# A change to a kernel

A Trainium2 kernel in raw Bass. Each change is traced through the code before it is run; then its result is given, and at the end why.

## The inputs

From the reference program:

~~~python
kernel_name = 'mk_conv_seq_d4_conv_nchw1024_r4_b827c9'
~~~

The reference program's inputs, by name, type and shape:

~~~text
x: float32 [1, 256, 32, 32]
L0_conv_mask: float32 [1, 4, 8, 8]
L0_conv_w1: float32 [64, 64, 1, 1]
L0_conv_w2: float32 [64, 16, 3, 3]
L0_conv_w3: float32 [256, 16, 1, 1]
L1_conv_w1: float32 [64, 256, 1, 1]
L1_conv_gn1_scale: float32 [64]
L1_conv_gn1_bias: float32 [64]
L1_conv_w_off: float32 [27, 64, 3, 3]
L1_conv_b_off: float32 [27]
L1_conv_w2: float32 [64, 64, 3, 3]
L1_conv_gn2_scale: float32 [64]
L1_conv_gn2_bias: float32 [64]
L1_conv_w3: float32 [256, 64, 1, 1]
L1_conv_gn3_scale: float32 [256]
L1_conv_gn3_bias: float32 [256]
L2_conv_w1: float32 [64, 256, 1, 1]
L2_conv_b1: float32 [64]
L2_conv_w_off: float32 [18, 64, 3, 3]
L2_conv_b_off: float32 [18]
L2_conv_w2: float32 [64, 64, 3, 3]
L2_conv_b2: float32 [64]
L2_conv_w3: float32 [256, 64, 1, 1]
L2_conv_b3: float32 [256]
L3_conv_theta_w: float32 [16, 256]
L3_conv_theta_b: float32 [16]
L3_conv_phi_w: float32 [16, 256]
L3_conv_phi_b: float32 [16]
L3_conv_g_w: float32 [16, 256]
L3_conv_g_b: float32 [16]
L3_conv_w_w: float32 [256, 16]
L3_conv_w_b: float32 [256]
L3_conv_bn_gamma: float32 [256]
L3_conv_bn_beta: float32 [256]
~~~

## The kernel

This version passes the check below. Parts that the changes do not touch are left out, as marked.

~~~python
from contextlib import ExitStack
import concourse.bass as bass
from concourse import mybir
F32 = mybir.dt.float32
F32R = mybir.dt.float32r
I32 = mybir.dt.int32
ALU = mybir.AluOpType
ACT = mybir.ActivationFunctionType
P = 128
C = 256
CT = C // P
H = W = 32
N = H * W
HALF = N // 2
TILES = N // P
ROWS = P // W
HID = 64
TAPS = 9
# ... lines 19 to 25 left out
IDLE = [13, 6, 14, 4, 12, 8, 10, 2, 6, 2, 0, 0, 3, 3, 1, 1]
# ... lines 27 to 30 left out
TAP_ENDS = [[sum(BESIDE[:u + 1]) >= n * TILES for u in range(UNITS)].index(True) for n in (1, 2)]
# ... lines 32 to 40 left out
D = 16
EPS = 1e-5
# ... lines 43 to 45 left out
PICK = 3 * GTAPS
RING = 5
FIRST = [("w1c", CT * G0), ("w1m", CT * GROUPS0), ("mask", 64), ("w2c", TAPS * G0),
         ("w2m", GROUPS0), ("w3c", HID), ("w3m", GROUPS0), ("ident", P)]
SECOND = [("g2", P), ("g8", P), ("own", 1 + TILES), ("sel", 3 * DENSE), ("ramp", 2 * W), ("pick", PICK),
          ("b1w1", CT * HID), ("b1off", (TAPS + 1) * OM), ("b1w2", PAIRS * HID), ("b1wd", DENSE * HID), ("b1w3", C),
# ... lines 52 to 67 stand in the diff
VS_AT = TILES // 2 * HID
B_FIRST = [4, 6]
B_C3 = 4
def width(fields):
    return sum(n for _, n in fields)
def conv_chain(nc, x_in, first_in, second_in, wb_in, out):
    with ExitStack() as ctx:
        def sb(name, shape, dt=F32):
            return ctx.enter_context(nc.sbuf_tensor(name, shape, dt))
        def sem(name):
            return ctx.enter_context(nc.semaphore(name))
        x0 = sb("x0", [P, CT, N])
        x1 = sb("x1", [P, CT, N])
        x2 = sb("x2", [P, CT, N])
        x3 = x1
        yo = x0
        first = sb("first", [P, width(FIRST)])
        second = sb("second", [P, width(SECOND)])
        fld = {}
        for tile, fields in ((first, FIRST), (second, SECOND)):
            at = 0
            for name, n in fields:
                fld[name] = tile[:, at:at + n]
                at += n
        ident = fld["ident"]
        mask_x = sb("mask_x", [P, 8, W])
        mask = sb("mask", [P, N])
# ... lines 95 to 97 left out
        feat = sb("feat", [P, HALF + W])
# ... lines 99 to 101 left out
        aux_own = sb("aux", [P, N], F32R)
        aux = aux_own[HID:HID + 4]
        om_sb = sb("om_sb", [2 * SLOT, N])
        om_split = sb("om_split", [P, N], F32R)
        m0 = sb("m0", [P, N])
        hid = 3 * [sb("hid", [P, HALF])]
# ... lines 108 to 123 left out
        V = sb("V", [P, TILES, 2, HID])
        V2 = sb("V2", [P, TILES, HID])
        VS = sb("VS", [P, DENSE, HID])
        near_x = sb("near_x", [P, N])
        w2bd = (near_x[:, 0:TAPS * HID]
                .rearrange("p (t g o) -> p t g o", t=TAPS, g=GROUPS0))
        hat_x = sb("hat_x", [P, DENSE, N])
        mod_x = m0
        pos_y = sb("pos_y", [P, 2, N])
        S_own = sb("S", [P, N])
        S = [S_own[:], x0[:, 0, :], x0[:, 1, :], mask[:]]
        sT = sb("sT", [P, 2, PAIRS, P])
        st = sb("st", [P, CT, 2, 6])
        mv = sb("mv", [P, CT, 2])
        gm = sb("gm", [P, CT, 2])
        var = sb("var", [P, CT])
        rstd = sb("rstd", [P, CT])
        sc = sb("sc", [P, CT])
        nb = sb("nb", [P, CT])
# ... lines 143 to 153 stand in the diff
        s_first, s_second, s_wb = sem("s_first"), sem("s_second"), sem("s_wb")
        s_x = [sem(f"s_x{t}") for t in range(CT)]
        s_zero = sem("s_zero")
        s_const = sem("s_const")
        s_wbd = sem("s_wbd")
        s_masked = sem("s_masked")
# ... lines 160 to 172 left out
        s_hid = [sem(f"s_hid{b}") for b in range(3)]
        s_c3 = [sem(f"s_c3_{b}") for b in range(3)]
        s_t = [sem(f"s_t{b}") for b in range(3)]
        s_xa = [sem(f"s_xa{b}") for b in range(3)]
        s_xd = [sem(f"s_xd{b}") for b in range(3)]
        s_mv = sem("s_mv")
        s_gm = sem("s_gm")
        s_var = sem("s_var")
# ... lines 181 to 198 left out
        s_free = [sem(f"s_free{h}") for h in range(2)]
        s_nx = sem("s_nx")
        s_hx = sem("s_hx")
        s_hxm = sem("s_hxm")
        s_ny = sem("s_ny")
        s_S = sem("s_S")
# ... lines 205 to 214 stand in the diff
        block = ctx.enter_context(nc.Block())
        def half(ap, h):
# ... lines 217 to 222 stand in the diff
            return ap.rearrange("p (y x) -> p y x", x=W)
        def quarter(m, h):
            return ps[:, B_C3 + 2 * m + h, :]
        def chunks_at(u):
            return range(sum(BESIDE[:u]), sum(BESIDE[:u + 1]))
        def prepared_at(u, b):
            return [(i, axis) for i in range(DENSE) for axis in AXES
                    if axis < 3 - b and PREPARE[i][axis] == u]
        def pixels_om(h):
            return ps[:, B_OM + h, 0:TILES // 2 * PICK].rearrange("p (t o) -> p t o", o=PICK)
        def places(h):
# ... lines 234 to 240 stand in the diff
            return fills.index((b, PREPARE[i][axis], AXES.index(axis), i))
        def fill_bank(b, i, axis, h):
            return B_FIRST[axis] + h if i == 0 and axis < 2 else B_FILL[h]
        def fill_before(b, i, axis):
            n = fill(b, i, axis)
            if i == 0 and axis < 2:
# ... lines 247 to 251 left out
        def table_rows(tab, part):
            rows = tab.rearrange("r s e -> (r s) e").rearrange("(t p) e -> p t e", p=P)
            return rows[:, part * TILES // 2:(part + 1) * TILES // 2, :]
        def table_source(part):
            return (feat_t[:, part * TILES // 2:(part + 1) * TILES // 2]
                    .rearrange("p t s e -> p t (s e)"))
        @block.sync
        def _(sp):
# ... lines 260 to 266 stand in the diff
                sp.wait_ge(s_ftD, b + 1)
                sp.dma_start(table_rows(table[b], 1), table_source(1)).then_inc(s_tab[b], 16)
            for h, m in OUT_QUARTERS:
                sp.wait_ge(s_yo[m], h + 1)
                sp.dma_start(half(out[m], h), half(yo[:, m, :], h)).then_inc(s_out, 16)
            sp.wait_ge(s_out, 16 * len(QUARTERS))
        @block.gpsimd
        def _(pool):
            pool.memset(zeros[:], 0.0).then_inc(s_zero, 1)
            pool.memset(split[:].bitcast(F32), 0.0).then_inc(s_const, 1)
            for b in range(2):
# ... lines 278 to 284 stand in the diff
                                   ALU.pow).then_inc(s_pow, 1)
            def gathers(b):
                pool.wait_ge(s_tab[b], 32)
                for t in range(TILES):
                    done = b * TILES + t
                    if t % (TILES // 2) == 0:
# ... lines 291 to 306 left out
        def _(dve):
            steps = [0]
            bias_steps = [0]
            def then(ins):
                steps[0] += 1
                ins.then_inc(s_d, 1)
                dve.wait_ge(s_d, steps[0])
            def channel_stats(p, m, parts):
                for i in range(m):
                    then(dve.bn_aggr(mv[0:p, i, :], st[0:p, i, 0:parts, :].rearrange("p a b -> p (a b)")))
                for i in range(m):
                    ins = dve.scalar_tensor_tensor(out=mv[0:p, i, 1:2], in0=mv[0:p, i, 0:1],
                                                   scalar=mv[0:p, i, 0:1], in1=mv[0:p, i, 1:2],
                                                   op0=ALU.mult, op1=ALU.add)
                    ins.then_inc(s_mv, 1) if i == m - 1 else then(ins)
            def scale_bias(norm, p, m, mean, gamma, beta):
                then(dve.tensor_scalar(nb[0:p, 0:m], mean, -1.0, None, ALU.mult))
                dve.wait_ge(s_pow, norm)
                then(dve.tensor_tensor(sc[0:p, 0:m], rstd[0:p, 0:m], gamma, ALU.mult))
                for i in range(m):
                    dve.scalar_tensor_tensor(out=nb[0:p, i:i + 1], in0=nb[0:p, i:i + 1],
                                             scalar=sc[0:p, i:i + 1], in1=beta[:, i:i + 1],
                                             op0=ALU.mult, op1=ALU.add).then_inc(s_sb, 1)
                bias_steps[0] += m
                dve.wait_ge(s_sb, bias_steps[0])
            def group_norm(norm, p, m, gamma, beta):
# ... lines 333 to 339 left out
                dve.tensor_scalar(var[0:p, 0:m], var[0:p, 0:m], -1.0, EPS, ALU.mult,
                                  ALU.add).then_inc(s_var, 1)
                scale_bias(norm, p, m, gm[0:p, 0:m, 0], gamma, beta)
            def split_image(b, image):
                low, high = slice(0, HID), slice(HID, P)
                dve.tensor_copy(split[low, half_rows(0), 1:1 + W],
                                as_rows(image[low, 0:HALF])).then_inc(s_hi[b], 1)
                dve.wait_ge(s_hi[b], 1)
                dve.tensor_tensor(split[high, half_rows(0), 1:1 + W], as_rows(image[low, 0:HALF]),
                                  split[low, half_rows(0), 1:1 + W].bitcast(F32),
                                  ALU.subtract).then_inc(s_lo[b], 1)
                dve.wait_ge(s_hi_up[b], 1)
                dve.tensor_tensor(split[low, half_rows(1), 1:1 + W], as_rows(image[high, 0:HALF]),
                                  split[high, half_rows(1), 1:1 + W].bitcast(F32),
                                  ALU.subtract).then_inc(s_lo[b], 1)
# ... lines 355 to 357 left out
            dve.tensor_tensor(w1bd[:], w1c[:, :, None, :].to_broadcast([P, CT, GROUPS0, G0]),
                              w1m[:, :, :, None].to_broadcast([P, CT, GROUPS0, G0]),
                              ALU.mult).then_inc(s_wbd, 1)
# ... lines 361 to 371 left out
            dve.tensor_tensor(w2s[:, :, 1], w2, w2s[:, :, 0].bitcast(F32),
                              ALU.subtract).then_inc(s_wbd, 1)
            dve.tensor_tensor(w3bd[:], fld["w3c"][:, None, :].to_broadcast([P, GROUPS0, HID]),
                              fld["w3m"][:, :, None].to_broadcast([P, GROUPS0, HID]),
                              ALU.mult).then_inc(s_wbd, 1)
            dve.wait_ge(s_const, 6)
            dve.wait_ge(s_c1[0], 1)
            then(dve.tensor_tensor(m0[:, 0:HALF], ps[:, B_C1, :], mask[:, 0:HALF], ALU.mult))
            dve.scalar_tensor_tensor(out=m0[:, 0:HALF], in0=m0[:, 0:HALF], scalar=0.0,
                                     in1=mask[:, 0:HALF], op0=ALU.max, op1=ALU.mult).then_inc(s_masked, 1)
# ... lines 382 to 384 left out
            dve.tensor_copy(sel[:].rearrange("p d a q -> p (d a) q"),
                            fld["sel"][:, :, None].to_broadcast([P, 3 * DENSE, P])).then_inc(s_sel, 1)
            dve.tensor_tensor(as_rows(aux), fld["ramp"][HID:HID + 4, None, 0:W].to_broadcast([4, H, W]),
                              fld["ramp"][HID:HID + 4, W:2 * W, None].to_broadcast([4, H, W]),
                              ALU.add).then_inc(s_aux, 1)
            def offset_operands(b):
                w = fld[f"b{b + 1}off"].rearrange("p (t o) -> p t o", o=OM)
                then(dve.tensor_copy(offw[b][:, :, 0, 0:OM], w))
                dve.tensor_tensor(offw[b][:, :, 1, 0:OM], w, offw[b][:, :, 0, 0:OM].bitcast(F32),
                                  ALU.subtract).then_inc(s_offw, 1)
            offset_operands(0)
            for h in range(2):
# ... lines 397 to 399 left out
                dve.scalar_tensor_tensor(out=hid[0][side(h)], in0=m0[side(h), 0:HALF], scalar=0.0,
                                         in1=mask[side(h), 0:HALF], op0=ALU.max,
                                         op1=ALU.mult).then_inc(s_hid[0], 1)
            for q, (h, m) in enumerate(QUARTERS):
                if h:
                    dve.wait_ge(s_c3[0], q + 1)
                    dve.tensor_scalar(half(x1[:, m, :], h), quarter(m, h), 0.0, None,
                                      ALU.max).then_inc(s_xd[0], 1)
            offset_operands(1)
            def weigh(b):
                dve.wait_ge(s_V, 2 * b + 2)
                dve.tensor_scalar(V2[:].rearrange("p (h t) e -> p h (t e)", h=2),
                                  ps[:, B_V2:B_V2 + 2, 0:TILES // 2 * HID], -1.0, None,
                                  ALU.mult).then_inc(s_weigh, 1)
                dve.tensor_copy(VS[:].rearrange("p d e -> p (d e)"),
                                ps[:, B_V2, VS_AT:VS_AT + DENSE * HID]).then_inc(s_weigh, 1)
                dve.tensor_scalar(V[:].rearrange("p t d e -> p (t d e)"),
                                  ps[:, B_V:B_V + 2, :].rearrange("p h n -> p (h n)"), -1.0, None,
                                  ALU.mult).then_inc(s_weigh, 1)
            def sampling(b):
# ... lines 420 to 422 left out
                dve.tensor_reduce(feat_sum[:], feat[:, 0:HALF].rearrange("p (t q) -> p q t", q=P),
                                  mybir.AxisListType.X, ALU.add).then_inc(s_fsum, 1)
                if b:
                    dve.wait_ge(s_w4, 1)
                def indices(h):
                    n = slice(h * NP // 2, (h + 1) * NP // 2)
                    tiles = slice(h * TILES // 2, (h + 1) * TILES // 2)
# ... lines 430 to 436 left out
                    dve.scalar_tensor_tensor(out=idx[b][:, n].rearrange("p (t k) -> p t k", k=GTAPS),
                                             in0=low[:, tiles, 0:GTAPS], scalar=MAGIC,
                                             in1=row_y[:, n].rearrange("p (t k) -> p t k", k=GTAPS),
                                             op0=ALU.subtract, op1=ALU.add).then_inc(s_idx, 1)
                def low_parts(h):
                    dve.wait_ge(s_omhi, 2 * b + h + 1)
                    dve.tensor_tensor(half(om_split[2 * SLOT:], h), half(om_sb, h),
                                      half(om_split[0:2 * SLOT], h).bitcast(F32),
                                      ALU.subtract).then_inc(s_omlo, 1)
# ... lines 446 to 449 left out
                for h in range(2):
                    tiles = slice(h * TILES // 2, (h + 1) * TILES // 2)
                    dve.scalar_tensor_tensor(out=dist[:, tiles], in0=low[:, tiles], scalar=MAGIC,
                                             in1=places(h), op0=ALU.subtract,
                                             op1=ALU.subtract).then_inc(s_dist, 1)
# ... lines 455 to 464 left out
                dve.tensor_tensor(
                    w4, hx.rearrange("p r n -> p n r")[:, :, :, None].to_broadcast([P, NP, 2, 2]),
                    hy.rearrange("p r n -> p n r")[:, :, None, :].to_broadcast([P, NP, 2, 2]),
                    ALU.mult).then_inc(s_w4, 1)
                dve.wait_ge(s_w4, b + 1)
            def modulate(i):
# ... lines 471 to 473 left out
                dve.tensor_tensor(hat_x[:, i], hat_x[:, i], mod_x[:], ALU.mult).then_inc(s_hxm, 1)
                dve.wait_ge(s_hxm, i + 1)
            def taps_and_corners(b):
                def product(c):
# ... lines 478 to 486 left out
                    dve.scalar_tensor_tensor(out=S[cd % SRING], in0=near(cd), scalar=1.0,
                                             in1=hat_x[:, c // TILES], op0=ALU.min,
                                             op1=ALU.mult).then_inc(s_S, 1)
                for u in range(UNITS):
# ... lines 491 to 498 left out
                    dve.tensor_tensor(
# ... lines 500 to 502 left out
                        .to_broadcast([P, k1 - k0, CORNERS, HID]), ALU.mult).then_inc(s_gw, 1)
# ... lines 504 to 506 left out
                    dve.tensor_tensor(GA[:, :, k0:k1], GW[:, 0:2, k0:k1], GW[:, 2:4, k0:k1],
                                      ALU.add).then_inc(s_ga, 1)
# ... lines 509 to 513 left out
                    dve.tensor_tensor(GS[:, t % 2, k0:k1], GA[:, 0, k0:k1], GA[:, 1, k0:k1],
                                      ALU.add).then_inc(s_gs, 1)
            dve.wait_ge(s_c1[1], 1)
            then(dve.bn_stats(st[:, 0, 0, :], ps[:, B_C1, :]))
            channel_stats(P, 1, 1)
            group_norm(1, P, 1, fld["gn1s"], fld["gn1b"])
# ... lines 520 to 524 left out
            then(dve.bn_stats(st[:, 0, 0, :], ps[:, B_C1, :]))
            channel_stats(P, 1, 1)
            group_norm(2, P, 1, fld["gn2s"], fld["gn2b"])
            for q, (h, m) in enumerate(QUARTERS):
                dve.wait_ge(s_c3[1], q + 1)
                then(dve.bn_stats(st[:, m, h, :], quarter(m, h)))
            channel_stats(P, CT, 2)
            group_norm(3, P, CT, fld["gn3s"], fld["gn3b"])
            for h, m in QUARTERS:
                dve.scalar_tensor_tensor(out=half(x2[:, m, :], h), in0=quarter(m, h),
                                         scalar=sc[:, m:m + 1], in1=half(x1[:, m, :], h),
                                         op0=ALU.mult, op1=ALU.add).then_inc(s_t[1], 1)
            dve.wait_ge(s_pad[2], 1)
# ... lines 538 to 566 stand in the diff
                                         op0=ALU.mult, op1=ALU.add).then_inc(s_finD, 1)
                dve.wait_ge(s_finA, h + 1)
                dve.tensor_tensor(half(yo[:, 0, :], h), half(yo[:, 0, :], h), half(x3[:, 0, :], h),
                                  ALU.add).then_inc(s_yo[0], 1)
        @block.scalar
        def _(act):
            act.dma_start(x0[:, 0, :], x_in[0]).then_inc(s_x[0], 16)
            act.wait_ge(s_zero, 1)
            act.activation(warm[:], zeros[0:H, 0:1], ACT.Sigmoid)
            act.wait_ge(s_const, 1)
            act.wait_ge(s_masked, 1)
            act.activation(split[HID:P, half_rows(1), 1:1 + W], as_rows(m0[HID:P, 0:HALF]),
                           ACT.Copy).then_inc(s_hi_up[0], 1)
            for h in range(2):
                act.wait_ge(s_c2[0], h + 1)
                act.activation(m0[side(h), 0:HALF], ps[side(1 - h), B_OM + h, :], ACT.Copy).then_inc(s_low, 1)
            for q, (h, m) in enumerate(QUARTERS):
                if not h:
                    act.wait_ge(s_c3[0], q + 1)
                    act.activation(half(x1[:, m, :], h), quarter(m, h), ACT.Relu).then_inc(s_xa[0], 1)
            def features(b, scale, bias):
                act.wait_ge(s_c1[b], 1)
                act.activation(feat[:, 0:HALF], ps[:, B_C1, :], ACT.Relu,
                               scale=1.0 if scale is None else scale[:, 0:1],
                               bias=bias[:, 0:1]).then_inc(s_pad[b], 1)
                act.activation(feat[0:HID, HALF:], ps[HID:P, B_C1, 0:W], ACT.Relu,
                               scale=1.0 if scale is None else scale[HID:P, 0:1],
                               bias=bias[HID:P, 0:1]).then_inc(s_pad[b], 1)
                act.wait_ge(s_pad[b], 1)
                act.activation(split[HID:P, half_rows(1), 1:1 + W], as_rows(feat[HID:P, 0:HALF]),
                               ACT.Copy).then_inc(s_hi_up[b], 1)
            def sampling(b):
                act.wait_ge(s_tr, 2 * b + 1)
                act.activation(feat_t[:, 0:TILES // 2].rearrange("p j s e -> p (j s e)"), ps[:, B_FT[0], :],
                               ACT.Copy).then_inc(s_ftA, 1)
                for h in range(2):
                    act.wait_ge(s_omc, 2 * b + h + 1)
                    act.activation(half(om_sb, h), ps[0:2 * SLOT, B_OFF + h, :],
                                   ACT.Copy).then_inc(s_omA, 1)
                    act.wait_ge(s_omA, 2 * b + h + 1)
                    act.activation(half(om_split[0:2 * SLOT], h), half(om_sb, h),
                                   ACT.Copy).then_inc(s_omhi, 1)
            def pixel_hats(b):
# ... lines 610 to 614 left out
                for r in range(2):
                    act.activation(absd[:, r].rearrange("p a (t k) -> p t a k", k=GTAPS),
                                   dist[:].rearrange("p t (a k) -> p t a k", k=GTAPS),
                                   ACT.Abs, bias=float(r)).then_inc(s_abs, 1)
                act.wait_ge(s_abs, 2 * b + 2)
                act.activation(hat[:], absd[:], ACT.Relu, scale=-1.0, bias=1.0).then_inc(s_hat, 1)
            def distance_x(b, i):
# ... lines 622 to 625 left out
                for h in range(2):
                    act.wait_ge(s_full[h], n + 1)
                    act.activation(half(near_x, h), ps[:, fill_bank(b, i, 0, h), :], ACT.Abs,
                                   bias=fld["own"][:, 0:1]).then_inc(s_free[h], 1)
            def hats_x(b, i):
# ... lines 631 to 634 left out
                act.activation(hat_x[:, i], near_x[:], ACT.Relu, scale=-1.0, bias=1.0).then_inc(s_hx, 1)
            def prepare_modulation(b, i):
# ... lines 637 to 639 left out
                for h in range(2):
                    act.wait_ge(s_full[h], n + 1)
                    act.activation(half(mod_x, h), ps[:, fill_bank(b, i, 2, h), :],
                                   ACT.Sigmoid).then_inc(s_free[h], 1)
            def prepare_y(b, i):
# ... lines 645 to 648 left out
                for h in range(2):
                    act.wait_ge(s_full[h], n + 1)
                    act.activation(half(pos_y[:, done % 2], h), ps[:, fill_bank(b, i, 1, h), :],
                                   ACT.Copy).then_inc(s_free[h], 1)
# ... lines 653 to 661 left out
            def chunk(b, c):
# ... lines 663 to 666 left out
                        act.wait_ge(s_free[h], fill(b, i, 1) + 1)
                if cd >= NRING:
                    act.wait_ge(s_S, cd - NRING + 1)
                act.activation(near(cd), pos_y[:, (b * DENSE + i) % 2], ACT.Abs,
                               bias=fld["own"][:, 1 + t:2 + t]).then_inc(s_ny, 1)
            def hidden(h):
# ... lines 673 to 685 stand in the diff
                hats_x(b, 0)
                if b == 0:
                    prepare_modulation(b, 0)
                prepare_y(b, 0)
                for u in range(UNITS):
                    for c in chunks_at(u + AHEAD):
# ... lines 692 to 697 left out
                    act.activation(sT[:, t % 2, q.start:q.stop], ps[:, B_ST, q.start * P:q.stop * P]
                                   .rearrange("p (q n) -> p q n", n=P), ACT.Copy).then_inc(s_sT, 1)
# ... lines 700 to 705 left out
            act.activation(hid[1][:], ps[:, B_C1, :], ACT.Relu,
                           scale=sc[:, 0:1], bias=nb[:, 0:1]).then_inc(s_hid[1], 2)
            for q, (h, m) in enumerate(QUARTERS):
                act.wait_ge(s_t[1], q + 1)
                act.activation(half(x2[:, m, :], h), half(x2[:, m, :], h), ACT.Relu,
                               bias=nb[:, m:m + 1]).then_inc(s_xd[1] if h else s_xa[1], 1)
# ... lines 712 to 725 stand in the diff
                               scale=sc[:, 0:1], bias=nb[:, 0:1]).then_inc(s_finA, 1)
                act.wait_ge(s_finD, h + 1)
                act.activation(half(yo[:, 1, :], h), half(yo[:, 1, :], h), ACT.Identity,
                               bias=nb[:, 1:2]).then_inc(s_yo[1], 1)
        @block.tensor
        def _(pe):
            def keep_clock(bank, n, operand=ident):
                for _ in range(n):
                    pe.matmul(ps[:, bank, 0:P], operand, operand, start=True, stop=True)
            def conv1(b, weights, src, ready):
                for t in range(CT):
                    for h in range(2):
                        pe.wait_ge(ready[h], t + 1)
                        mm = pe.matmul(ps[side(h), B_C1, :], weights[:, t, :], half(src[:, t, :], h),
                                       start=(t == 0), stop=(t == CT - 1))
                mm.then_inc(s_c1[b], 1)
            def residual(src, quarters):
                for h, m in quarters:
                    pe.matmul(quarter(m, h), ident, half(src[:, m, :], h), start=True, stop=False)
            def conv3(b, weights, start):
                pe.wait_ge(s_hid[b], 2)
                for m in range(CT):
                    for h in range(2):
                        pe.matmul(quarter(m, h), weights[side(h), m * P:(m + 1) * P], hid[b][side(h)],
                                  start=start, stop=True).then_inc(s_c3[b], 1)
            def group_stats(norm, p, m, matrix):
                pe.wait_ge(s_mv, norm)
                pe.matmul(ps[0:p, B_OM, 0:2 * m], matrix[0:p, 0:p],
                          mv[0:p, 0:m, :].rearrange("p m s -> p (m s)"),
                          start=True, stop=True).then_inc(s_gm, 1)
            def features(b):
                pe.wait_ge(s_pad[b + 1], 2)
                for t in range(TILES // 2):
                    for h in range(2):
                        for below in range(2):
                            at = t * P + below * HID
                            first_col = t * P + below * W
                            tr = pe.transpose(ps[:, B_FT[h], at:at + HID],
                                              feat[side(h), first_col:first_col + P], ident[side(h), side(h)])
                        if t == TILES // 2 - 1:
                            tr.then_inc(s_tr, 1)
                keep_clock(7, IDLE[10 + b])
                pe.wait_ge(s_offw, b + 1)
                def to_pixels(h):
                    pe.wait_ge(s_omA, 2 * b + h + 1)
                    for t in range(TILES // 2):
                        om = pe.matmul(ps[:, B_OM + h, t * PICK:(t + 1) * PICK],
                                       half(om_sb, h)[:, t * P:(t + 1) * P], fld["pick"][0:2 * SLOT],
                                       start=True, stop=True)
                    om.then_inc(s_om, 1)
                for h in range(2):
# ... lines 777 to 782 left out
                                       split[:, r:r + H // 2, k % 3:k % 3 + W],
                                       start=(k == 0), stop=False)
                        if h and k == 3:
                            to_pixels(0)
                    if not b:
                        pe.wait_ge(s_aux, 1)
# ... lines 789 to 798 stand in the diff
                    for t in range(TILES // 2):
                        for h in range(2):
                            n = weights.stop - weights.start
                            mm = pe.matmul(ps[:, place + h, t * n:(t + 1) * n], feat[side(h), t * P:(t + 1) * P],
                                           dense_weights[side(h), weights], start=True, stop=True)
                    return mm
                pe.wait_ge(s_ftA, b + 1)
                pe.wait_ge(s_ftD, b + 1)
                weighted(B_V, slice(0, 2 * HID)).then_inc(s_V, 1)
                def constant_terms():
                    weighted(B_V2, slice(2 * HID, 3 * HID))
# ... lines 810 to 812 left out
                def position(i, axis):
                    for h in range(2):
# ... lines 815 to 822 left out
                        pe.matmul(ps[:, fill_bank(b, i, axis, h), :], sel[:, i, axis, :], half(om_split, h),
# ... lines 824 to 827 left out
                def dense(c):
                    pe.wait_ge(s_S, b * CHUNKS + c + 1)
                    i, t = divmod(c, TILES)
                    if t == 0:
                        if c == 0:
                            pe.wait_ge(s_weigh, 3 * b + 3)
                        for h in range(2):
                            pe.matmul(ps[side(h), B_C1, :], VS[:, i, :], half(hat_x[:, i], h),
                                      start=(c == 0), stop=False)
                    for h in range(2):
                        mm = pe.matmul(ps[side(h), B_C1, :], V2[:, t, :] if i == 2 else V[:, t, i, :],
                                       half(S[(b * CHUNKS + c) % SRING], h), start=False,
                                       stop=(c == CHUNKS - 1 and h == 0))
                        if c == CHUNKS - 1 and h == 0:
                            mm.then_inc(s_c2[b + 1], 1)
                    mm.then_inc(s_dense, 1)
                def pairs(u):
                    return PART_PAIRS[u % 2]
                def contract(u):
                    t = u // len(PARTS)
                    pe.wait_ge(s_sT, b * UNITS + u + 1)
                    for q in pairs(u):
                        mm = pe.matmul(ps[side(t // 4), B_C1, t % 4 * P:(t % 4 + 1) * P], w[:, q, :],
                                       sT[:, t % 2, q], start=False, stop=(u == UNITS - 1 and q == PAIRS - 1))
                    if u == UNITS - 1:
                        mm.then_inc(s_c2[b + 1], 1)
# ... lines 854 to 861 left out
                def residual_at(u):
                    i = u - (UNITS - len(RESIDUAL))
                    return QUARTERS[sum(RESIDUAL[:i]):sum(RESIDUAL[:i + 1])] if i >= 0 else []
                for u in range(UNITS):
# ... lines 866 to 879 left out
                    for q in pairs(u):
                        mm = pe.transpose(ps[:, B_ST, q * P:(q + 1) * P],
                                          GS[:, t % 2, 2 * q:2 * q + 2, :].rearrange("p k e -> p (k e)"), ident)
                    mm.then_inc(s_st, 1)
                    if sum(BESIDE[:u + 1]) == 0:
# ... lines 885 to 907 stand in the diff
            pe.wait_ge(s_wbd, 1)
            for t in range(CT):
                pe.wait_ge(s_x[t], 16)
                for h in range(2):
                    mm = pe.matmul(ps[side(h), B_C1, :], w1bd[:, t].rearrange("p g o -> p (g o)"),
                                   half(x0[:, t, :], h), start=(t == 0), stop=(t == CT - 1))
            mm.then_inc(s_c1[0], 1)
            residual(x0, QUARTERS[:3])
            pe.wait_ge(s_wbd, 2)
            for h in range(2):
                for k in range(TAPS):
# ... lines 919 to 921 left out
                    mm = pe.matmul(ps[:, B_OM + h, :], w2s[:, k].rearrange("p s o -> p (s o)"),
                                   split[:, r0:r0 + H // 2, k % 3:k % 3 + W],
                                   start=(k == 0), stop=(k == TAPS - 1))
                mm.then_inc(s_c2[0], 1)
            residual(x0, QUARTERS[3:])
# ... lines 927 to 929 left out
            conv1(1, fld["b1w1"].rearrange("p (t o) -> p t o", o=HID), x1, (s_xa[0], s_xd[0]))
            keep_clock(7, IDLE[1])
            group_stats(1, P, 1, fld["g2"])
            keep_clock(7, IDLE[2])
            features(0)
            deform(0, fld["b1w2"], fld["b1wd"])
            keep_clock(7, IDLE[3])
            group_stats(2, P, 1, fld["g2"])
            keep_clock(7, IDLE[4])
            conv3(1, fld["b1w3"], True)
            keep_clock(0, IDLE[5])
            group_stats(3, P, CT, fld["g8"])
            keep_clock(0, IDLE[6])
            conv1(2, fld["b2w1"].rearrange("p (t o) -> p t o", o=HID), x2, (s_xa[1], s_xd[1]))
# ... lines 944 to 972 stand in the diff
    w1m = np.zeros((P, CT, GROUPS0), np.float32)
    for t in range(CT):
        w1m[p, t, 2 * t + p // HID] = 1
    wm = np.zeros((P, GROUPS0), np.float32)
    wm[p, p % HID // G0] = 1
    own = np.zeros((P, 1 + TILES), np.float32)
    own[:, 0] = -(p % W)
    own[:, 1:] = -(p // W)[:, None] - ROWS * np.arange(TILES)
    sel = np.zeros((P, DENSE, 3), np.float32)
    for i in range(DENSE):
        for axis in range(3):
            sel[np.arange(4) * SLOT + axis * TAPS + GTAPS + i, i, axis] = 1
    pick = np.zeros((P, PICK), np.float32)
    for axis in range(3):
        for k in range(GTAPS):
            pick[np.arange(2) * SLOT + axis * TAPS + k, axis * GTAPS + k] = 1
    ramp = np.zeros((P, 2, W), np.float32)
    ramp[HID, 0] = ramp[HID + 3, 0] = 1
    ramp[HID + 1, 0] = ramp[HID + 2, 1] = np.arange(W)
    return {"w1m": w1m, "w2m": wm, "w3m": wm, "ident": np.eye(P, dtype=np.float32),
            "g2": np.kron(np.ones((2, 2)), np.kron(np.eye(HID // 2), np.full((2, 2), 1 / 4))).astype(np.float32),
            "g8": np.kron(np.eye(P // 8), np.full((8, 8), 1 / 8)).astype(np.float32),
            "own": own, "sel": sel, "pick": pick, "ramp": ramp}
def pack(fields, parts):
    import numpy as np
    packed = np.zeros((P, width(fields)), np.float32)
    at = 0
    for name, n in fields:
        a = parts[name]
        a = a.reshape(a.shape[0], -1)
# ... lines 1003 to 1005 left out
def lay_out(i):
    import numpy as np
    def col(v):
        return v.reshape(-1, P).T
    def twice(v):
        return np.concatenate([v, v]).reshape(P, 1)
    def taps(w):
        return np.tile(w.reshape(w.shape[0], HID, TAPS).transpose(1, 2, 0), (2, 1, 1))
    def offsets(w, bias):
# ... lines 1015 to 1017 left out
        k = np.arange(TAPS)
        laid[HID + 0, TAPS, :n] = bias
# ... lines 1020 to 1024 left out
    def channels(w):
        return w.reshape(w.shape[0], CT, P).transpose(2, 1, 0)
    def dense(w):
        w = w.reshape(HID, HID, TAPS)[:, :, GTAPS:].transpose(1, 2, 0)
        return np.concatenate([w, w])
    def pairs(w):
        w = w.reshape(HID, HID, TAPS).transpose(2, 1, 0)[:GTAPS]
        return w.reshape(PAIRS, P, HID).transpose(1, 0, 2)
    def both(w):
        return np.concatenate([w.reshape(C, HID).T, w.reshape(C, HID).T])
    def rows(v):
        return np.broadcast_to(v.reshape(1, -1), (P, v.size))
    xy = [2 * k + 1 for k in range(TAPS)] + [2 * k for k in range(TAPS)]
    w1 = i["L0_conv_w1"].reshape(CT, 2, G0, HID).transpose(1, 3, 0, 2).reshape(P, CT * G0)
    m = i["L0_conv_mask"].reshape(GROUPS0, 64)
    w3 = i["L0_conv_w3"].reshape(GROUPS0, HID, G0).transpose(0, 2, 1).reshape(HID, HID)
    w2 = taps(i["L0_conv_w2"].reshape(GROUPS0, G0, G0, 3, 3).transpose(1, 0, 2, 3, 4)
              .reshape(G0, HID, 3, 3))
    parts = dict(constants())
    parts.update({
        "w1c": w1, "mask": np.tile(np.repeat(m, G0, 0), (2, 1)), "w2c": w2, "w3c": np.concatenate([w3, w3]),
        "b1w1": channels(i["L1_conv_w1"].reshape(HID, C)), "b1off": offsets(i["L1_conv_w_off"], i["L1_conv_b_off"]),
        "b1w2": pairs(i["L1_conv_w2"]),
        "b1wd": dense(i["L1_conv_w2"]), "b2wd": dense(i["L2_conv_w2"]),
        "b1w3": both(i["L1_conv_w3"]),
        "gn1s": twice(i["L1_conv_gn1_scale"]), "gn1b": twice(i["L1_conv_gn1_bias"]),
        "gn2s": twice(i["L1_conv_gn2_scale"]), "gn2b": twice(i["L1_conv_gn2_bias"]),
        "gn3s": col(i["L1_conv_gn3_scale"]), "gn3b": col(i["L1_conv_gn3_bias"]),
        "b2w1": channels(i["L2_conv_w1"].reshape(HID, C)), "b2off": offsets(i["L2_conv_w_off"][xy], i["L2_conv_b_off"][xy]),
# ... lines 1054 to 1064 stand in the diff
def kernel(**inputs):
    import numpy as np
    import concourse.bacc as bacc
    from concourse.bass_utils import run_bass_kernel_spmd as run
    arrays = {f"in_{k}": np.ascontiguousarray(v)
              for k, v in lay_out({k: np.asarray(v) for k, v in inputs.items()}).items()}
# ... lines 1071 to 1073 left out
    out = nc.dram_tensor("out", (CT, P, N), F32, kind="ExternalOutput").ap()
    conv_chain(nc, *args, out)
    r = run(nc, [arrays], core_ids=[0])
    return r.results[0]["out"].reshape(1, C, H, W)
~~~

## The check

Each version is built for the chip and then run in the instruction-level simulator with its race detector on. The run must end, and the outputs must be finite and agree with the reference within bounds. A version can fail by a data race, a semaphore race, a deadlock, NaN or inf, wrong values, a read of memory that it has not written, or a refusal by the build. The simulator fills memory that was never written with NaN and refuses most reads of bytes that still belong to an earlier tile.

## Change 1, to the kernel above

~~~diff
--- before.py
+++ after.py
@@ -52,16 +52,20 @@
           ("gn1s", 1), ("gn1b", 1), ("gn2s", 1), ("gn2b", 1), ("gn3s", CT), ("gn3b", CT),
           ("b2w1", CT * HID), ("b2off", (TAPS + 1) * OM), ("b2w2", PAIRS * HID), ("b2wd", DENSE * HID), ("b2w3", C),
           ("b2b1", 1), ("b2b2", 1), ("b2b3", CT),
-          ("tpgw", CT * 4 * D), ("pgb", 2 * D), ("thb", 1), ("www", C),
+          ("tpgw", CT * 4 * D), ("tpgb", 1), ("www", C),
           ("bns", CT), ("bnb", CT)]
 B_C1 = 0
 B_FT = [1, 0]
-B_TPG = [1, 0]
+B_TPG = 1
+B_PIX = 2
+B_GRAM = 0
+B_ATT = 1
+B_KA = 2
+B_MOM = 3
 B_OM = 2
 B_ST = 2
 B_FILL = [1, 3]
 B_NEAR = 4
-B_SMALL = 3
 B_OFF = 4
 B_V = 0
 B_V2 = 6
@@ -143,11 +147,13 @@
         zeros = sb("zeros", [P, P])
         warm = sb("warm", [H, 1])
         half_neg = sb("half_neg", [P, CT])
-        pgT = near_x[0:2 * D]
-        pg = sb("pg", [P, TILES, 2 * D])
-        th = sb("th", [2 * D, N])
-        mt = sb("mt", [D, D])
-        at_w = sb("at_w", [D + 1, C])
+        tpg = near_x[:, 0:HALF]
+        tpg_t = sb("tpg_t", [P, TILES // 2, 2, 4 * D])
+        gram = sb("gram", [4 * D, 4 * D])
+        at_w = sb("at_w", [P, C])
+        k_at = sb("k_at", [D, C])
+        ones = sb("ones", [D, 1])
+        moments = sb("moments", [P, CT, 3])
         ps = ctx.enter_context(nc.psum_tensor("ps", [P, 8, 512], F32))
         table = [nc.dram_tensor(f"table{b}", (N // 2, 2, P), F32, kind="Internal").ap()
                  for b in range(2)]
@@ -205,10 +211,13 @@
         s_dense = sem("s_dense")
         s_st = sem("s_st")
         s_sT = sem("s_sT")
-        s_pgm, s_pg = sem("s_pgm"), sem("s_pg")
         s_tpg = sem("s_tpg")
-        s_th, s_pgT = sem("s_th"), sem("s_pgT")
-        s_mtm, s_mt, s_atm, s_at = sem("s_mtm"), sem("s_mt"), sem("s_atm"), sem("s_at")
+        s_tpgA, s_tpgD = sem("s_tpgA"), sem("s_tpgD")
+        s_pix = sem("s_pix")
+        s_pixA, s_pixD = sem("s_pixA"), sem("s_pixD")
+        s_gramm, s_gram = sem("s_gramm"), sem("s_gram")
+        s_atm, s_atA, s_atD = sem("s_atm"), sem("s_atA"), sem("s_atD")
+        s_kam, s_ka, s_mom = sem("s_kam"), sem("s_ka"), sem("s_mom")
         s_wy, s_out = sem("s_wy"), sem("s_out")
         s_finA, s_finD = sem("s_finA"), sem("s_finD")
         s_yo = [sem(f"s_yo{m}") for m in range(CT)]
@@ -217,6 +226,8 @@
             return ap[:, h * HALF:(h + 1) * HALF]
         def side(h):
             return slice(h * HID, (h + 1) * HID)
+        def pixels(i):
+            return tpg_t[:, 2 * i:2 * i + 2].rearrange("p t h e -> p (t h e)")
         def half_rows(h):
             return slice(1 + h * H // 2, 1 + (h + 1) * H // 2)
         def as_rows(ap):
@@ -234,7 +245,6 @@
             return pixels_om(h)[:, :, 0:2 * GTAPS]
         QUARTERS = [(h, m) for m in range(CT) for h in range(2)]
         OUT_QUARTERS = [(h, m) for h in range(2) for m in range(CT)]
-        LAST_QUARTERS = [(0, 1), (0, 0), (1, 0), (1, 1)]
         fills = sorted((b, PREPARE[i][axis], AXES.index(axis), i) for b in range(2) for i in range(DENSE)
                        for axis in range(3 - b))
         def fill(b, i, axis):
@@ -260,7 +270,8 @@
             sp.dma_start(first[:], first_in).then_inc(s_first, 16)
             sp.dma_start(x0[:, 1, :], x_in[1]).then_inc(s_x[1], 16)
             sp.dma_start(second[:], second_in).then_inc(s_second, 16)
-            sp.dma_start(at_w[D:D + 1, :], wb_in).then_inc(s_wb, 16)
+            for h in range(2):
+                sp.dma_start(at_w[h * HID + D:h * HID + D + 1, :], wb_in).then_inc(s_wb, 16)
             for b in range(2):
                 sp.wait_ge(s_ftA, b + 1)
                 sp.dma_start(table_rows(table[b], 0), table_source(0)).then_inc(s_tab[b], 16)
@@ -278,7 +289,7 @@
                 pool.memset(offw[b][:].bitcast(F32), 0.0).then_inc(s_const, 1)
             pool.memset(feat[:, HALF:], 0.0).then_inc(s_const, 1)
             pool.memset(half_neg[:], -0.5).then_inc(s_const, 1)
-            pool.memset(th[:], 1.0).then_inc(s_const, 1)
+            pool.memset(ones[:], 1.0).then_inc(s_const, 1)
             def power(norm, p, m):
                 pool.wait_ge(s_var, norm)
                 pool.tensor_tensor(rstd[0:p, 0:m], var[0:p, 0:m], half_neg[0:p, 0:m],
@@ -538,29 +549,31 @@
             split_image(2, feat)
             sampling(1)
             taps_and_corners(1)
-            for q, (h, m) in enumerate(LAST_QUARTERS):
-                if m:
-                    dve.wait_ge(s_c3[2], q + 1)
-                    dve.tensor_scalar(half(x3[:, m, :], h), quarter(m, h), fld["b2b3"][:, m:m + 1], 0.0,
-                                      ALU.add, ALU.max).then_inc(s_xd[2], 1)
-            for h in range(2):
-                dve.wait_ge(s_pgm, h + 1)
-                tiles = slice(h * TILES // 2, (h + 1) * TILES // 2)
-                dve.tensor_tensor(pg[:, tiles], ps[:, B_OM + h, 0:TILES * D]
-                                  .rearrange("p (t e) -> p t e", e=2 * D),
-                                  fld["pgb"][:, None, :].to_broadcast([P, TILES // 2, 2 * D]),
-                                  ALU.add).then_inc(s_pg, 1)
-            dve.wait_ge(s_mtm, 1)
-            dve.tensor_scalar(mt[:], ps[0:D, B_SMALL, 0:D], 1.0 / N, None, ALU.mult).then_inc(s_mt, 1)
+            for m in range(CT):
+                dve.wait_ge(s_c3[2], 2 * m + 2)
+                dve.tensor_scalar(half(x3[:, m, :], 1), quarter(m, 1), fld["b2b3"][:, m:m + 1], 0.0,
+                                  ALU.add, ALU.max).then_inc(s_xd[2], 1)
+            dve.wait_ge(s_tpg, 1)
+            dve.tensor_scalar(tpg[:, HALF // 2:], ps[:, B_TPG, HALF // 2:], fld["tpgb"][:, 0:1], None,
+                              ALU.add).then_inc(s_tpgD, 1)
+            dve.wait_ge(s_pix, 1)
+            dve.tensor_copy(pixels(0), ps[:, B_PIX, 0:2 * P]).then_inc(s_pixD, 1)
+            dve.wait_ge(s_gramm, 1)
+            dve.tensor_scalar(gram[:], ps[0:4 * D, B_GRAM, 0:4 * D], 1.0 / N, None, ALU.mult).then_inc(s_gram, 1)
             dve.wait_ge(s_atm, 1)
-            dve.tensor_copy(at_w[0:D, :], ps[0:D, B_SMALL, 0:C]).then_inc(s_at, 1)
-            for q, (h, m) in enumerate(QUARTERS):
-                dve.wait_ge(s_wy, q + 1)
-                then(dve.bn_stats(st[:, m, h, :], quarter(m, h)))
+            dve.tensor_copy(at_w[0:D, :], ps[0:D, B_ATT, 0:C]).then_inc(s_atD, 1)
+            dve.wait_ge(s_kam, 1)
+            dve.wait_ge(s_atD, 1)
+            dve.tensor_tensor(k_at[:], ps[0:D, B_KA, 0:C], at_w[0:D, :], ALU.mult).then_inc(s_ka, 1)
+            dve.wait_ge(s_mom, 1)
+            then(dve.tensor_copy(moments[:].rearrange("p m s -> p (m s)"), ps[:, B_MOM, 0:3 * CT]))
             for m in range(CT):
-                then(dve.bn_aggr(mv[:, m, :], st[:, m, :, :].rearrange("p a b -> p (a b)")))
-            dve.tensor_scalar(var[:], mv[:, :, 1], EPS, None, ALU.add).then_inc(s_var, 1)
-            scale_bias(4, P, CT, mv[:, :, 0], fld["bns"], fld["bnb"])
+                then(dve.scalar_tensor_tensor(out=var[:, m:m + 1], in0=moments[:, m, 1:2],
+                                              scalar=moments[:, m, 1:2], in1=moments[:, m, 2:3],
+                                              op0=ALU.mult, op1=ALU.subtract))
+            dve.tensor_scalar(var[:], var[:], -1.0, EPS, ALU.mult, ALU.add).then_inc(s_var, 1)
+            scale_bias(4, P, CT, moments[:, :, 0], fld["bns"], fld["bnb"])
+            dve.wait_ge(s_wy, 2 * CT)
             for h in range(2):
                 dve.scalar_tensor_tensor(out=half(yo[:, 1, :], h), in0=quarter(1, h),
                                          scalar=sc[:, 1:2], in1=half(x3[:, 1, :], h),
@@ -673,13 +686,10 @@
                 act.wait_ge(s_c2[2], h + 1)
                 act.activation(hid[2][side(h)], ps[side(h), B_C1, :], ACT.Relu,
                                bias=fld["b2b2"][side(h)]).then_inc(s_hid[2], 1)
-            def result(h):
-                act.wait_ge(s_c3[2], LAST_QUARTERS.index((h, 0)) + 1)
-                act.activation(half(x3[:, 0, :], h), quarter(0, h), ACT.Relu,
-                               bias=fld["b2b3"][:, 0:1]).then_inc(s_xa[2], 1)
-            def phi_g(h):
-                act.wait_ge(s_tpg, h + 1)
-                act.activation(half(pgT, h), ps[2 * D:4 * D, B_TPG[h], :], ACT.Copy).then_inc(s_pgT, 1)
+            def result(m):
+                act.wait_ge(s_c3[2], 2 * m + 1)
+                act.activation(half(x3[:, m, :], 0), quarter(m, 0), ACT.Relu,
+                               bias=fld["b2b3"][:, m:m + 1]).then_inc(s_xa[2], 1)
             def samples(b):
                 distance_x(b, 0)
                 pixel_hats(b)
@@ -712,14 +722,17 @@
             features(2, None, fld["b2b1"])
             sampling(1)
             samples(1)
-            result(0)
             hidden(1)
-            phi_g(0)
-            result(1)
-            phi_g(1)
-            for h in range(2):
-                act.activation(half(th[0:D], h), ps[0:D, B_TPG[h], :], ACT.Identity,
-                               bias=fld["thb"][0:D]).then_inc(s_th, 1)
+            for m in range(CT):
+                result(m)
+            act.wait_ge(s_tpg, 1)
+            act.activation(tpg[:, 0:HALF // 2], ps[:, B_TPG, 0:HALF // 2], ACT.Identity,
+                           bias=fld["tpgb"][:, 0:1]).then_inc(s_tpgA, 1)
+            act.wait_ge(s_pix, 2)
+            act.activation(pixels(1), ps[:, B_PIX + 1, 0:2 * P], ACT.Copy).then_inc(s_pixA, 1)
+            act.wait_ge(s_atm, 1)
+            act.activation(at_w[HID:HID + D, :], ps[HID:HID + D, B_ATT, 0:C], ACT.Copy).then_inc(s_atA, 1)
+            act.wait_ge(s_wy, 2 * CT)
             act.wait_ge(s_sb, 1 + 1 + CT + CT)
             for h in range(2):
                 act.activation(half(yo[:, 0, :], h), quarter(0, h), ACT.Identity,
@@ -789,10 +802,12 @@
                     pe.matmul(ps[0:2 * SLOT, B_OFF + h, :], offw[b][HID:HID + 4, TAPS].rearrange("p s o -> p (s o)"),
                               half(aux, h), start=False, stop=True).then_inc(s_omc, 1)
                 to_pixels(1)
-            def last_conv3(h, m):
-                pe.wait_ge(s_hid[2], h + 1)
-                pe.matmul(quarter(m, h), fld["b2w3"][side(h), m * P:(m + 1) * P], hid[2][side(h)],
-                          start=False, stop=True).then_inc(s_c3[2], 1)
+            def last_conv3():
+                pe.wait_ge(s_hid[2], 2)
+                for m in range(CT):
+                    for h in range(2):
+                        pe.matmul(quarter(m, h), fld["b2w3"][side(h), m * P:(m + 1) * P], hid[2][side(h)],
+                                  start=False, stop=True).then_inc(s_c3[2], 1)
             def deform(b, weights, dense_weights):
                 w = weights.rearrange("p (q o) -> p q o", o=HID)
                 def weighted(place, weights):
@@ -885,23 +900,29 @@
                         keep_clock(0, IDLE[8 + u])
                     positions(u)
                 contract(UNITS - 1)
-                if b:
-                    last_conv3(0, 1)
-                    last_conv3(0, 0)
             tpgw = fld["tpgw"].rearrange("p (t e) -> p t e", e=4 * D)
-            def theta_phi_g(h):
-                first = [m for half_of, m in LAST_QUARTERS if half_of == h]
-                for i in first:
-                    pe.wait_ge(s_xd[2] if i else s_xa[2], h + 1)
-                    mm = pe.matmul(ps[0:4 * D, B_TPG[h], :], tpgw[:, i, :], half(x3[:, i, :], h),
-                                   start=(i == first[0]), stop=(i == first[-1]))
+            def theta_phi_g():
+                for m in range(CT):
+                    for h in range(2):
+                        pe.wait_ge(s_xd[2] if h else s_xa[2], m + 1)
+                        mm = pe.matmul(ps[side(h), B_TPG, :], tpgw[:, m, :], half(x3[:, m, :], h),
+                                       start=(m == 0), stop=(m == CT - 1))
                 mm.then_inc(s_tpg, 1)
-            def phi_g_to_pixels(h):
-                pe.wait_ge(s_pgT, h + 1)
-                for t in range(TILES // 2):
-                    tr = pe.transpose(ps[:, B_OM + h, t * 2 * D:(t + 1) * 2 * D],
-                                      half(pgT, h)[:, t * P:(t + 1) * P], ident[0:2 * D, 0:2 * D])
-                tr.then_inc(s_pgm, 1)
+            def to_pixel_rows(i):
+                for t in range(2 * i, 2 * i + 2):
+                    tr = pe.transpose(ps[:, B_PIX + i, t % 2 * P:(t % 2 + 1) * P], tpg[:, t * P:(t + 1) * P], ident)
+                tr.then_inc(s_pix, 1)
+            def products(i):
+                for t in range(2 * i, 2 * i + 2):
+                    for h in range(2):
+                        mm = pe.matmul(ps[0:4 * D, B_GRAM, 0:4 * D], tpg_t[:, t, h, :], tpg_t[:, t, h, :],
+                                       start=(t == 0 and h == 0), stop=(t == TILES // 2 - 1 and h == 1))
+                return mm
+            def attended(m):
+                for h in range(2):
+                    rows = slice(h * HID, h * HID + D + 1)
+                    pe.matmul(quarter(m, h), at_w[rows, m * P:(m + 1) * P], tpg[rows],
+                              start=True, stop=True).then_inc(s_wy, 1)
             pe.wait_ge(s_zero, 1)
             keep_clock(7, IDLE[0], zeros[:])
             pe.wait_ge(s_first, 16)
@@ -944,29 +965,41 @@
             keep_clock(7, IDLE[7])
             features(1)
             deform(1, fld["b2w2"], fld["b2wd"])
-            theta_phi_g(0)
-            last_conv3(1, 0)
-            last_conv3(1, 1)
-            phi_g_to_pixels(0)
-            theta_phi_g(1)
+            last_conv3()
+            theta_phi_g()
             keep_clock(7, IDLE[13])
-            phi_g_to_pixels(1)
+            pe.wait_ge(s_tpgA, 1)
+            to_pixel_rows(0)
+            pe.wait_ge(s_tpgD, 1)
+            to_pixel_rows(1)
             keep_clock(7, IDLE[14])
-            pe.wait_ge(s_pg, 2)
-            for t in range(TILES):
-                mm = pe.matmul(ps[0:D, B_SMALL, 0:D], pg[:, t, D:2 * D], pg[:, t, 0:D],
-                               start=(t == 0), stop=(t == TILES - 1))
-            mm.then_inc(s_mtm, 1)
+            pe.wait_ge(s_pixD, 1)
+            products(0)
+            pe.wait_ge(s_pixA, 1)
+            products(1).then_inc(s_gramm, 1)
             keep_clock(7, IDLE[15])
-            pe.wait_ge(s_mt, 1)
-            pe.matmul(ps[0:D, B_SMALL, 0:C], mt[:], fld["www"][0:D], start=True, stop=True).then_inc(s_atm, 1)
-            keep_clock(2, IDLE[12])
-            pe.wait_ge(s_at, 1)
-            pe.wait_ge(s_wb, 16)
-            pe.wait_ge(s_th, 2)
-            for h, m in QUARTERS:
-                pe.matmul(quarter(m, h), at_w[:, m * P:(m + 1) * P], half(th[0:D + 1], h),
-                          start=True, stop=True).then_inc(s_wy, 1)
+            pe.wait_ge(s_gram, 1)
+            for h in range(2):
+                mm = pe.matmul(ps[h * HID:h * HID + D, B_ATT, 0:C], gram[2 * D:3 * D, 3 * D:4 * D],
+                               fld["www"][2 * D:3 * D], start=True, stop=True)
+            mm.then_inc(s_atm, 1)
+            keep_clock(7, IDLE[12])
+            pe.wait_ge(s_atD, 1)
+            pe.matmul(ps[0:D, B_KA, 0:C], gram[0:D, 0:D], at_w[0:D, :], start=True, stop=True).then_inc(s_kam, 1)
+            pe.wait_ge(s_wb, 32)
+            for m in range(CT):
+                for n in range(2):
+                    rows = slice(0, D + 1 - n)
+                    pe.matmul(ps[:, B_MOM, 3 * m + n:3 * m + n + 1], at_w[rows, m * P:(m + 1) * P],
+                              gram[rows, D:D + 1], start=True, stop=True)
+            pe.wait_ge(s_atA, 1)
+            attended(0)
+            pe.wait_ge(s_ka, 1)
+            for m in range(CT):
+                mm = pe.matmul(ps[:, B_MOM, 3 * m + 2:3 * m + 3], k_at[:, m * P:(m + 1) * P], ones[:],
+                               start=True, stop=True)
+            mm.then_inc(s_mom, 1)
+            attended(1)
 def constants():
     import numpy as np
     p = np.arange(P)
@@ -1054,11 +1087,11 @@
         "b2w2": pairs(i["L2_conv_w2"]),
         "b2w3": both(i["L2_conv_w3"]),
         "b2b1": twice(i["L2_conv_b1"]), "b2b2": twice(i["L2_conv_b2"]), "b2b3": col(i["L2_conv_b3"]),
-        "tpgw": channels(np.concatenate([i["L3_conv_theta_w"], i["L3_conv_theta_w"],
-                                         i["L3_conv_phi_w"], i["L3_conv_g_w"]])),
-        "pgb": rows(np.concatenate([i["L3_conv_phi_b"], i["L3_conv_g_b"]])),
-        "thb": i["L3_conv_theta_b"].reshape(D, 1),
-        "www": i["L3_conv_w_w"].T, "bns": col(i["L3_conv_bn_gamma"]), "bnb": col(i["L3_conv_bn_beta"]),
+        "tpgw": channels(np.concatenate([i["L3_conv_theta_w"], np.zeros_like(i["L3_conv_theta_w"]),
+                                         i["L3_conv_g_w"], i["L3_conv_phi_w"]])),
+        "tpgb": twice(np.concatenate([i["L3_conv_theta_b"], np.ones(1, np.float32), np.zeros(D - 1, np.float32),
+                                      i["L3_conv_g_b"], i["L3_conv_phi_b"]])),
+        "www": np.tile(i["L3_conv_w_w"].T, (3, 1)), "bns": col(i["L3_conv_bn_gamma"]), "bnb": col(i["L3_conv_bn_beta"]),
     })
     return {"x": i["x"].reshape(CT, P, N), "first": pack(FIRST, parts), "second": pack(SECOND, parts),
             "w_b": i["L3_conv_w_b"].reshape(1, C)}
~~~

### Trace

1. Hunks in order.
 - Fields: `tpgb` replaces `pgb` and `thb`. Banks become `B_TPG`=1, `B_PIX`=2 and 3, `B_GRAM`=0, `B_ATT`=1, `B_KA`=2, `B_MOM`=3.
 - Buffers: `tpg` (a view of `near_x`), `tpg_t`, `gram`, a 128-row `at_w`, `k_at`, `ones`, `moments`.
 - Semaphores: new names per stage. `pixels(i)` is added and `LAST_QUARTERS` removed.
 - Sync: two bias DMAs into `at_w`. Pool: the memset now fills `ones`.
 - Vector: tail rewritten, with `bn_stats` replaced by moments.
 - Scalar: `result(m)`, half of `tpg`, `pixels(1)`, the upper `at_w`.
 - Tensor: `last_conv3()` as one block, then projection, transposes, Gram, attention and moments.
 - Host: weights laid out as theta, zeros, g, phi; `www` tiled three times.

2. Does the moved `hidden(1)` close a cycle? The Scalar queue now runs `samples(1)`, `hidden(1)`, `result(0)`, `result(1)`. `hidden(1)` needs `s_c2[2]` at 2, given by the final `contract`, which no longer has a conv3 in front of it. `last_conv3()` needs `s_hid[2]` at 2. The old kernel's half 1 needed the same count, so the unprinted call of `hidden(0)` supplies the other increment. No cycle.

3. Do the conv3 counts match? The order (m,h) = 00, 01, 10, 11 gives `s_c3[2]` 1, 2, 3, 4. Scalar waits for 1 and 3 and reads banks 4 and 6. Vector waits for 2 and 4 and reads banks 5 and 7. Each reader meets its own quarter. The projection then waits for `m + 1` on `s_xa[2]` or `s_xd[2]`, so values 1 and 2 match the m loop.

4. Can `keep_clock(7, IDLE[13])` destroy quarter (1,1)? The projection's last trip waits for `s_xd[2]` at 2, which follows Vector's read of bank 7. The three dummy matmuls come afterwards, and `attended(1)` later starts bank 7 afresh on the same queue. Closed.

5. Projection: outputs go to `ps[side(h), 1, :]`, 64 rows by 512 columns. For m=0 each side starts its own quadrants, and m=1 accumulates. Alternating sides do not clear each other's bits, since the Trainium skill's PSUM page scopes a clear to a bank and the written quadrants. `mm.then_inc(s_tpg, 1)` sits on the last matmul, and matmuls complete in program order by the TensorE page.

6. Who touches bank 1 next? Scalar waits `s_tpg` at 1 and reads `ps[:, B_TPG, 0:HALF // 2]`. Vector waits for the same value and reads `ps[:, B_TPG, HALF // 2:]`. Nothing orders these two reads, and they cover all four quadrants of one bank. They have no write between them and no shared bytes, so there is no ordinary data race. The Trainium skill's PSUM page nevertheless says concurrent ScalarE and VectorE reads collide on silicon even at disjoint columns. Whether the simulator's detector counts a read beside a read is not settled by the code. This remains the open risk.

7. Is `near_x` free for `tpg`? The last `near_x` readers are Scalar's own hats. `s_tpg` depends on `s_xa[2]`, incremented later on that strict FIFO, so Vector's write is behind them too. The outputs are columns 0 to 255 and 256 to 511, disjoint. Transposes for t=0,1 wait `s_tpgA`; t=2,3 wait `s_tpgD`.

8. Transposes: t=0,1 fill bank 2 columns 0 to 255; t=2,3 fill bank 3. `s_pix` reaches 1 then 2. Vector copies bank 2 at 1, Scalar bank 3 at 2. A transposed row is h*64+e, so `pixels(i)` as (t h e), 2*2*64 = 256 elements, agrees. `products(0)` waits for Vector's copy and `products(1)` for Scalar's. Eight matmuls accumulate in bank 0, with start only at t=0,h=0 and stop at t=3,h=1. `hidden`'s reads of bank 0 ended before `last_conv3()`. The clock matmuls stay in bank 7.

9. Are the values right? Rows per half are theta 0-15, ones 16, zeros 17-31, g 32-47, phi 48-63. `tpgb` has 16+1+15+16+16 = 64 entries, doubled to 128. Four tiles times two halves times 128 gives 1024 pixels, so `1.0 / N` normalises. `gram[32:48, 48:64]` is g by phi; with `www` rows 32-47, present because three 16-row tiles make 48 rows, it gives phi by channel. That is the former `mt` product. Operands start at partition 32, outputs at 0 and 64, all legal.

10. Are all `at_w` rows written? Two DMAs fill rows 16 and 80 and bring `s_wb` to 32. Vector fills 0-15, Scalar 64-79. Their concurrent reads of bank 1 lie in quadrants 0 and 2, so they do not collide. Before `attended(0)`, Tensor has waited `s_atD`, `s_wb` at 32 and `s_atA`; each half contracts 17 rows, including the ones row at 16 or 80.

11. Moments: column 16 of `gram` is mean theta, with 1 in row 16. Column 3m is the mean with bias, 3m+1 the mean without it, and 3m+2 the sum of `k_at`, which is the uncentred second moment without bias. Vector forms mean squared minus that, then times -1 plus EPS: the variance. Bias cancels. Each column is one complete matmul, so repeated starts in bank 3 lose no partial sum.

12. Reuse and visibility: bank 1 is rewritten after `s_tpgA` and `s_tpgD`, bank 2 after `s_pixD`, bank 3 after `s_pixA`. Pool's memsets count 1+2+1+1+1 = 6, and Vector waited for 6, so `s_ka` carries the `ones` write to Tensor. Vector waits `s_atD` before rereading `at_w`. The variance inputs use `then`. `k_at` has one PSUM and one SBUF input.

13. The tail: `s_var` gets its fourth increment and Pool's fourth power is still needed. `s_sb` totals 1+1+2+2 = 6, as Scalar waits. The removed `bn_stats` waits had covered the quarters; both engines now wait `s_wy` at 4. Scalar reads banks 4 and 5, Vector 6 and 7. SBUF shrinks: `pg` and `th` free 5120 bytes, against about 3.4 KiB new.

14. Weighing: counts, layout and arithmetic close. The riskiest new access is the paired read of bank 1 in step 6. It has no ordering line, only the shared wait on a finished write, and its bytes and destinations are disjoint. A detector concerned with accesses that include a write would accept it; a strict bank check would report a PSUM conflict. The forecast leans to a pass, with the bank conflict as the main alternative.

Verdict before the run: it passes the check (chance of passing: 62 in 100).

### Result

The version failed with a data race.

~~~text
PsumBankConflict: PSUM bank conflict (core 0): Activation READ(ps) and the earlier DVE READ(ps) both use PSUM bank 1, partitions 0-31, and nothing orders them: the earlier instruction is DVE instruction #256 and engine Activation is only synchronized with DVE instructions through #255.
Prior Instruction I-1014 : DVE TensorScalarPtr wait:S[s_tpg]>=1 out=[dt.float32@near_x_set+256:[[1024, 128], [1, 256]]] in=[dt.float32@ps_set+768:[[4096, 128], [1, 256]], dt.float32@second_set+2572:[[2833, 128], [1, 1]]] op0=AluOpType.add reverse0=False op1=AluOpType.bypass reverse1=False apply_transpose=False is_tensor_scalar_addr=False is_scalar_tensor_tensor=False is_tensor_tensor_scan=False negate_second_output=False  update:S[s_tpgD]++1
Current Instruction I-1387 : ACT Activation wait:S[s_tpg]>=1 out=[dt.float32@near_x_set:[[1024, 128], [1, 256]]] in=[dt.float32@ps_set+512:[[4096, 128], [1, 256]], dt.float32@second_set+2572:[[2833, 128], [1, 1]], 1, 0] func=ActivationFunctionType.Identity  update:S[s_tpgA]++1
~~~

## Trying a fix

Step 6 found this fault. The message's prior instruction, DVE #256, reads `ps` columns 256 to 511 of bank 1; the Activation reads columns 0 to 255, and Activation is synchronized with DVE only through #255. Both wait for `s_tpg` alone. A repair must order the pair; Vector's wait for `s_tpgA` does.

~~~diff
--- before.py
+++ after.py
@@ -555,4 +555,5 @@
                                   ALU.add, ALU.max).then_inc(s_xd[2], 1)
             dve.wait_ge(s_tpg, 1)
+            dve.wait_ge(s_tpgA, 1)
             dve.tensor_scalar(tpg[:, HALF // 2:], ps[:, B_TPG, HALF // 2:], fld["tpgb"][:, 0:1], None,
                               ALU.add).then_inc(s_tpgD, 1)
~~~

Scalar increments `s_tpgA` when its bank 1 read completes, and Vector now reads only after that. Scalar's read needs only `s_tpg`, so no cycle forms, and no count changes. Tensor's first transposes already wait for `s_tpgA`. The later paired reads of `B_ATT` lie in partitions 0-15 and 64-79, in different quadrants. The pixel copies use banks 2 and 3. What remains is a fault that the first one hid, likely in values or the reworked tail. Chance of passing: 87 in 100.

The patched version passed the check.

The run confirms that Vector's wait for `s_tpgA` removes the bank 1 conflict, and that no other fault showed behind it; the patched version was not run on a chip. The patch cures the fault. It gives up only the overlap of the two bank 1 reads and keeps their split between the engines. Vector's wait for `s_tpg` is now redundant, since `s_tpgA` follows it. The try's "must order the pair" is too strict: keeping the two reads off a common bank and quadrant would also do. Ordering them the other way, with Scalar waiting for `s_tpgD`, would close no cycle in the printed code either; neither was run.

## Why change 1 failed

The rule is bank times 32-partition quadrant, reads against reads included. The Trainium skill's PSUM page states it, and the run shows that the check applies it. Before the change, Scalar alone read the `B_TPG` banks after the projection.

A chip would be harmed when the reads overlap, which a shared release makes likely. The PSUM page measured `PSUM_COLLISION`, status 1004 and mostly wrong data for a ScalarE read with a VectorE read. This kernel was not run on a chip.

The trace in hindsight. Step 6 had the fault: "Nothing orders these two reads, and they cover all four quadrants of one bank." It then left the detector's treatment of two reads open, and step 14 leaned to a pass by supposing that a detector might look only at pairs with a write. The check as printed fails a data race but does not name PSUM bank conflicts; the result shows that they are counted there. The PSUM page includes ScalarE-read with VectorE-read at disjoint columns. Together with the two `wait_ge(s_tpg, 1)` lines and the full-partition slices, that should have moved the forecast towards a failure before the run. Calling the destinations and bytes disjoint answered a different question.

Step 10 applied the quadrant rule correctly to bank 1's later reads, at partitions 0-15 and 64-79; the patched version keeps those.

Step 2 says that the final `contract` "no longer has a conv3 in front of it". It never had one: the old `last_conv3(0, 1)` and `last_conv3(0, 0)` came after `contract(UNITS - 1)`. The step's counts and its finding of no cycle hold.

Step 13's "about 3.4 KiB" is slightly high: 2048 + 256 + 1024 + 4 + 24 = 3356 bytes, or 3.28 KiB. The freed figure leaves out `mt`'s 64 bytes and the 128 bytes by which `second` shrinks. Neither affects the result.

To carry over. When a change splits the evacuation of one PSUM bank between Scalar and Vector by columns, check whether the reads share a quadrant and whether one engine waits for the other. Two accesses by different engines to one bank and quadrant with nothing to order them are a conflict, whatever their columns and even when both are reads; a wait of both for the same semaphore value does not order them.
